# A change to a kernel

A Trainium2 kernel in raw Bass. Each change is traced through the code before it is run; then its result is given, and at the end why.

## The inputs

From the reference program:

~~~python
kernel_name = 'mk_decoder_postln_d1_seqx_r8_675d49'
~~~

The reference program's inputs, by name, type and shape:

~~~text
x: float32 [4, 256, 256]
itok_BxS_13_99985: int32 [4, 256]
ctx_2048: float32 [4, 256, 256]
L0_attn_q_proj: float32 [256, 256]
L0_attn_k_proj: float32 [256, 256]
L0_attn_v_proj: float32 [256, 256]
L0_attn_o_proj: float32 [256, 256]
L0_ffn_Wr: float32 [256, 4]
L0_ffn_br: float32 [4]
L0_ffn_Wg: float32 [4, 256, 1024]
L0_ffn_Wu: float32 [4, 256, 1024]
L0_ffn_Wd: float32 [4, 1024, 256]
~~~

## The kernel

This version passes the check below. Parts that the changes do not touch are left out, as marked.

~~~python
from contextlib import ExitStack
import numpy as np
import concourse.bass as bass
import concourse.mybir as mybir
F32, F16, BF16, I32, U8 = (mybir.dt.float32, mybir.dt.float16, mybir.dt.bfloat16, mybir.dt.int32,
                          mybir.dt.uint8)
ALU, ACT, AX = mybir.AluOpType, mybir.ActivationFunctionType, mybir.AxisListType
P = 128
B, S, D = 4, 256, 256
H, DK = 16, 16
E, F = 4, 1024
T = B * S
NT = T // P
# ... lines 14 to 16 left out
NS = NT + E - 1
NA = NT - TB
NSA = NA + E - 1
DENSE_AT = (3, 6)
assert NSA + TB == NS and len(DENSE_AT) == TB
# ... lines 22 to 27 left out
SLOT = 64
# ... lines 29 to 35 left out
W_SCALE = 256.0
# ... lines 37 to 52 left out
WARM_START, WARM_GAP = 30, 8
DOWN = 2 * NK * F
def build(nc, x_tok, xT, ids, wqkvT, woT, ctxT, Wr, br, Wf, out):
    ctx = ExitStack()
    with ctx:
# ... lines 58 to 68 left out
        X1 = sb("X1", [P, NT, ROW], F32)
# ... lines 70 to 72 left out
        before = sb("before", [P, P], F16)
# ... lines 74 to 84 left out
        ids_sb = sb("ids_sb", [P, NT], I32)
        ge = sb("ge", [P, E + 1, NT], F32)
# ... lines 87 to 89 left out
        over = sb("over", [P, E, NT], F32)
# ... lines 91 to 98 left out
        tile_i = sb("tile_i", [P, 2, NS], I32)
# ... lines 100 to 114 left out
        pick = sb("pick", [P, E, TB], F32)
        rstd = sb("rstd", [P, 2], F32)
        ARENA = 73504
        arena = sb("arena", [P, ARENA // 4], F32)
# ... lines 119 to 140 left out
        QT = [QT0, QT1, wf_hi[:, tail:tail + H * S].rearrange("p (h t) -> p h t", h=H)]
        KT = [KT0, KT1, wf_hi[:, tail + H * S:].rearrange("p (h t) -> p h t", h=PAIRS)]
        Vs = carve([NT, VROW], F32)
# ... lines 144 to 177 left out
        first_hi.append(carve([NF, P], F16))
        first_lo.append(carve([NF, P], F16))
        first_hi.append(h_hi)
        first_lo.append(h_lo)
# ... lines 182 to 186 left out
        sorted2 = nc.dram_tensor("sorted2", [NSA * P, ROW], F32, kind="Internal").ap()
# ... lines 188 to 193 left out
        const_z, const_r, const_s, const_m, const_q2, row_z, fillrow = (sem(n) for n in (
            "const_z", "const_r", "const_s", "const_m", "const_q2", "row_z", "fillrow"))
# ... lines 196 to 205 left out
        link_v, link_g = sem("link_v"), sem("link_g")
        oh_rdy, cnt_rdy, cnt_sb, pos_rdy, tile_rdy = (sem(n) for n in ("oh_rdy", "cnt_rdy", "cnt_sb", "pos_rdy", "tile_rdy"))
        scat2, scat3 = sem("scat2"), sem("scat3")
        scat_out = [sem(f"scat_out{i}") for i in range(2)]
        ld2 = [sem(f"ld2_{i}") for i in range(NSA)]
# ... lines 211 to 215 left out
        oT_last, oT_hi_last, oT_lo_last, id_rdy, pick_rdy, scat3_sent = (sem(n) for n in (
            "oT_last", "oT_hi_last", "oT_lo_last", "id_rdy", "pick_rdy", "scat3_sent"))
# ... lines 218 to 236 left out
        def stacked_at(step):
            return 2 * TB + step // 2 if step % 2 == 0 and 2 * TB + step // 2 < NT else None
        def projected_at(step):
            return 2 * TB + (step + 1) // 2 if step % 2 == 1 and 2 * TB + (step + 1) // 2 < NT else None
# ... lines 241 to 284 left out
        def _(sp):
# ... lines 286 to 296 left out
            for scratch, rows in ((sorted2, NSA * P), (sorted3, NR3)):
                sp.dma_start(scratch.rearrange("(n p) d -> p n d", p=P),
                             fill[:, :].unsqueeze(1).to_broadcast([P, rows // P, ROW])).then_inc(filled, 16)
            def load(n):
# ... lines 301 to 305 left out
                elif n >= NCH - LATE:
                    sp.wait_ge(res1, NT)
# ... lines 308 to 314 left out
            def max_rows(b):
                sp.wait_ge(mT_done, b + 1)
                if b == 0:
                    sp.wait_ge(const_z, 1)
                    sp.wait_ge(const_q2, 2)
                row = 3 * DK
                rows = QT[b % 3][row:row + 1, :, :].rearrange("o h (t k r) -> o k (h t) r", t=TB, r=32)
# ... lines 322 to 334 left out
            sp.wait_ge(scat2, 16 * NA)
# ... lines 336 to 343 left out
            for i in range(NS):
                row = sp.value_load(row_i[0:1, i:i + 1], min_val=0, max_val=NR3 - P)
# ... lines 346 to 349 left out
        def _(pool):
            g = nc.gpsimd
            links = [0]
            def link(ins):
                links[0] += 1
                ins.then_inc(link_g, 1)
                pool.wait_ge(link_g, links[0])
            g.iota(tiles[:, :], pattern=[[1, NS]], base=0, channel_multiplier=0,
                   allow_small_or_imprecise_dtypes=True)
            g.iota(steps[:, :], pattern=[[P, NS]], base=0, channel_multiplier=0,
                   allow_small_or_imprecise_dtypes=True)
            g.iota(region[:, :], pattern=[[T, E]], base=0, channel_multiplier=0,
                   allow_small_or_imprecise_dtypes=True)
            g.memset(cnt[:, :, :], 0.0)
            g.memset(reset[:, :, :], 1.0)
            g.memset(reset_e[:, :, :], 1.0)
            g.memset(ones[:, :].bitcast(F32), float(np.array([0x3C003C00], np.uint32).view(np.float32)[0]))
            g.memset(identH[:, :].bitcast(F32), 0.0)
            link(g.memset(before[:, :].bitcast(F32), 0.0))
            g.memset(reset[:, :, 0:1], 0.0)
            g.memset(reset_e[:, :, 0:1], 0.0)
            g.affine_select(out=before[:, :], in_=before[:, :], compare_op=ALU.is_ge, fill=1.0,
                            base=0, pattern=[[-1, P]], channel_multiplier=1).then_inc(const_r, 1)
            for j in range(2):
                g.memset(Qs[j][:, :, 3, :], 0.0)
                g.memset(Ks[j][:, :, 3, :], 0.0)
            link(g.affine_select(out=identH[:, :], in_=identH[:, :], compare_op=ALU.not_equal, fill=1.0,
                                 base=0, pattern=[[-1, P]], channel_multiplier=1))
            for j in range(2):
                last = g.memset(Ks[j][:, :, 3, 0:1], 1.0)
            last.then_inc(const_s, 1)
            g.memset(identB[:, :].bitcast(F32), 0.0)
            g.memset(Vs[:, :, 0:H * VW].rearrange("p t (h c) -> p t h c", c=VW)[:, :, :, DK], 1.0)
            g.memset(Vs[:, :, H * VW:VROW], 0.0)
            link(g.memset(maskS[:, :, :].bitcast(F32), 0.0))
            g.affine_select(out=identB[:, :], in_=identB[:, :], compare_op=ALU.not_equal, fill=1.0,
                            base=0, pattern=[[-1, P]], channel_multiplier=1)
            g.affine_select(out=maskS[:, :, :], in_=maskS[:, :, :], compare_op=ALU.is_ge, fill=NEG,
                            base=0, pattern=[[0, G], [-1, P]], channel_multiplier=1).then_inc(const_m, 1)
            g.memset(identF[:, :], 0.0)
            link(g.memset(maskT[:, :, :].bitcast(F32), 0.0))
            g.affine_select(out=identF[:, :], in_=identF[:, :], compare_op=ALU.not_equal, fill=1.0,
                            base=0, pattern=[[-1, P]], channel_multiplier=1)
# ... lines 393 to 398 stand in the diff
            g.memset(QT[1][0:SLOT, 1::2, :].bitcast(F32), 0.0).then_inc(const_q2, 1)
            pool.wait_ge(const_q2, 2)
            link(g.memset(fill[:, :], 0.0))
            g.memset(fill[:, D:D + 1], PAD_TOKEN).then_inc(fillrow, 1)
            g.memset(minus_half[:, :], -0.5)
            g.memset(X1[:, :, D + 1:D + 2], 0.0)
            link(g.iota(X1[:, :, D], pattern=[[P, NT]], base=0, channel_multiplier=1,
                        allow_small_or_imprecise_dtypes=True))
            def inv_std(var, n, out_sem):
                link(g.tensor_scalar(veps[:, 0:n], var, EPS, None, ALU.add))
                g.tensor_tensor(rstd[:, 0:n], veps[:, 0:n], minus_half[:, 0:n], ALU.pow).then_inc(out_sem, 1)
            def scatter2(b):
                for j in range(TB):
                    tt = TB * b + j
                    pool.wait_ge(x1_rdy, tt + 1)
                    g.indirect_dma_start(sorted2[:, :], bass.IndirectOffsetOnAxis(ap=pos_i[:, tt:tt + 1], axis=0),
                                         X1[:, tt, :], None, bounds_check=NSA * P - 1,
                                         oob_is_err=False).then_inc(scat2, 16)
            pool.wait_ge(st_rdy, 2 * NG)
            g.memset(QT[0][DK * 2:SLOT, 1::2, :].bitcast(F32), 0.0).then_inc(row_z, 1)
            pool.wait_ge(filled, 32)
            pool.wait_ge(pos_rdy, 1)
            for b in range(B - 1):
                pool.wait_ge(mv1, TB * (b + 1))
                inv_std(mv[:, :, 1], TB, rs1)
                if b == 1:
                    for j, at_ in enumerate(DENSE_AT):
                        g.tensor_copy(XS[:, at_, D:D + 2], X1[:, NA + j, D:D + 2]).then_inc(id_rdy, 1)
                scatter2(b)
            for j in range(TB):
                tt = NA + j
                pool.wait_ge(mv1, tt + 1)
                link(g.tensor_scalar(veps[:, j:j + 1], mv[:, j, 1:2], EPS, None, ALU.add))
                g.tensor_tensor(rstd[:, j:j + 1], veps[:, j:j + 1], minus_half[:, 0:1], ALU.pow).then_inc(rs1, 1)
            def inv_std2(i):
                pool.wait_ge(mv2, i + 1)
                link(g.tensor_scalar(veps[:, i % 2:i % 2 + 1], mv[:, i % 2, 1:2], EPS, None, ALU.add))
                g.tensor_tensor(rstd[:, i % 2:i % 2 + 1], veps[:, i % 2:i % 2 + 1], minus_half[:, 0:1],
                                ALU.pow).then_inc(rs2, 1)
# ... lines 438 to 467 left out
        def _(act):
            a = nc.scalar
            def split_hi(n):
                src, arrived, value = staged(n)
                act.wait_ge(arrived, value)
                if ORDER[n] < NCTX:
                    act.wait_ge(proj_v, NT)
                a.activation(chunk_dst(ORDER[n], True), src, ACT.Copy, scale=W_SCALE).then_inc(c_hi, 1)
# ... lines 476 to 479 left out
            def proj_hi(tt):
# ... lines 481 to 489 left out
                a.activation(Ks[j][:, :, 0:3:2, :], qk[:, 1].unsqueeze(2).to_broadcast(rep), ACT.Copy,
                             scale=1 / W_SCALE).then_inc(qkv_hi, 1)
                a.activation(Qs[j][:, :, 0:2, :], qk[:, 0].unsqueeze(2).to_broadcast(rep), ACT.Copy,
                             scale=1 / W_SCALE).then_inc(qkv_hi, 1)
                if tt < NT - 1:
                    value_copy(tt)
            def value_copy(tt):
                act.wait_ge(proj_v, tt + 1)
                a.activation(v_heads(tt)[:, :, 0:DK],
                             ps[:, bank_v(tt), 0:D].rearrange("p (h c) -> p h c", h=H), ACT.Copy,
                             scale=1 / W_SCALE).then_inc(qkv_hi, 1)
            def q_odds(tt):
                b, j = divmod(tt, TB)
                act.wait_ge(qT_rdy, tt + 1)
                a.activation(QT[b % 3][SLOT:P, 1::2, j * P:(j + 1) * P],
                             ps16(bank_qT(tt), slice(SLOT, P)).rearrange("p (h t) -> p h t", h=PAIRS),
                             ACT.Copy).then_inc(q_odd, 1)
            x_split(0)
            for k in range(NK):
                act.wait_ge(in_wqkv[k], 16)
                a.activation(wqkv_hi[:, k], wqkv_st[:, k], ACT.Copy, scale=W_SCALE).then_inc(w_hi, 1)
# ... lines 511 to 542 left out
            a.activation(wo_hi, wo_st, ACT.Copy, scale=W_SCALE).then_inc(w_hi, 1)
            n = 0
            for step in range(STEPS):
# ... lines 546 to 555 left out
                if b == 1 and g == 2:
                    value_copy(NT - 1)
# ... lines 558 to 582 left out
            for s in range(NS + LOGIT_LAG):
# ... lines 584 to 593 left out
                if k is not None:
# ... lines 595 to 597 left out
                    a.activation(sg_s, ps[:, 1, 0:D], ACT.Silu, scale=1 / W_SCALE).then_inc(sg2, 1)
                if j is not None:
                    split_hi(n)
                    n += 1
                    for half in range(2):
# ... lines 603 to 605 left out
                        a.activation(sg[:, half * 512:(half + 1) * 512], ps[:, (1, 7)[half], :], ACT.Silu,
                                     scale=1 / W_SCALE).then_inc(bsg, 1)
# ... lines 608 to 647 left out
            def silu(i, half):
# ... lines 649 to 651 left out
                a.activation(sg[:, half * 512:(half + 1) * 512], ps[:, 2 * half, :], ACT.Silu,
                             scale=1 / W_SCALE).then_inc(sg3, 1)
# ... lines 654 to 680 left out
        def _(dve):
            v = nc.vector
            links = [0]
            def link(ins):
                links[0] += 1
                ins.then_inc(link_v, 1)
                dve.wait_ge(link_v, links[0])
            def split_lo(n):
                dve.wait_ge(c_hi, n + 1)
                v.scalar_tensor_tensor(out=chunk_dst(ORDER[n], False), in0=staged(n)[0], scalar=W_SCALE,
                                       in1=chunk_dst(ORDER[n], True), op0=ALU.mult,
                                       op1=ALU.subtract).then_inc(c_lo, 1)
            def slot_tiles(which, n):
                link(v.tensor_tensor(over[:, :, :], run[:, :, n - 1:n].to_broadcast([P, E, NT]),
                                     steps[:, 0:NT].unsqueeze(1).to_broadcast([P, E, NT]), ALU.is_gt))
                link(v.reduce_sum(nt_e[:, :], over[:, :, :], AX.X))
                link(v.tensor_tensor_scan(end_e[:, :], reset[:, 0, 1:1 + E], nt_e[:, :], 0.0, ALU.mult, ALU.add))
                link(v.tensor_tensor(tile_ge[:, :, :], tiles[:, :].unsqueeze(2).to_broadcast([P, NS, E - 1]),
                                     end_e[:, 0:E - 1].unsqueeze(1).to_broadcast([P, NS, E - 1]), ALU.is_ge))
                link(v.reduce_sum(tile_e[:, :], tile_ge[:, :, :], AX.X))
                v.tensor_copy(tile_i[:, which, :], tile_e[:, :]).then_inc(tile_rdy, 1)
            def running():
                link(v.tensor_tensor_scan(run[:, :, :].rearrange("p e i -> p (e i)"),
                                          reset[:, :, :].rearrange("p e i -> p (e i)"),
                                          cnt[:, :, :].rearrange("p e i -> p (e i)"), 0.0, ALU.mult, ALU.add))
            def counts():
                dve.wait_ge(cnt_rdy, 1)
                v.tensor_copy(cum[:, 0:NA, :], ps[:, 7, 0:NA * E].rearrange("p (i e) -> p i e", e=E))
                v.tensor_copy(cnt[:, :, 0:NA], ps[:, 7, 256:256 + NA * E].rearrange("p (i e) -> p e i", e=E)
                              ).then_inc(cnt_sb, 1)
            def slots():
                link(v.tensor_tensor(base_e[:, :], end_e[:, :], nt_e[:, :], ALU.subtract))
                link(v.tensor_tensor(run[:, :, 0:NA], run[:, :, 0:NA], cnt[:, :, 0:NA], ALU.subtract))
                link(v.scalar_tensor_tensor(out=run[:, :, 0:NA], in0=base_e[:, :].unsqueeze(2).to_broadcast([P, E, NA]),
                                            scalar=float(P), in1=run[:, :, 0:NA], op0=ALU.mult, op1=ALU.add))
                link(v.tensor_tensor(where[:, 0:NA, :], cum[:, 0:NA, :],
                                     run[:, :, 0:NA].rearrange("p e i -> p i e"), ALU.add))
                link(v.tensor_tensor(where[:, 0:NA, :], where[:, 0:NA, :], oh[:, 0:NA, :], ALU.mult))
                link(v.reduce_sum(pos[:, 0:NA], where[:, 0:NA, :], AX.X))
                v.tensor_copy(pos_i[:, 0:NA], pos[:, 0:NA]).then_inc(pos_rdy, 1)
            def logits(part):
# ... lines 722 to 730 left out
                v.tensor_tensor(lg[:, r, :], lg[:, r, :], top[:, r].unsqueeze(2).to_broadcast([P, n, E]),
                                ALU.subtract).then_inc(lg_sb, 1)
            def top_expert(part):
# ... lines 734 to 737 left out
                link(v.tensor_tensor_scan(where[:, r, :].rearrange("p i e -> p (i e)"),
                                          reset_e[:, r, :].rearrange("p i e -> p (i e)"),
                                          ohf[:, r, :].rearrange("p i e -> p (i e)"), 0.0, ALU.mult, ALU.add))
                link(v.scalar_tensor_tensor(out=ohf[:, r, :], in0=where[:, r, :], scalar=1.0, in1=ohf[:, r, :],
                                            op0=ALU.is_equal, op1=ALU.mult))
                v.tensor_tensor(oh[:, r, :], ohf[:, r, :], valid[:, r].unsqueeze(2).to_broadcast([P, n, E]),
                                ALU.mult).then_inc(oh_rdy, 1)
            def top_weight(part):
                r = slice(*PARTS[part])
                dve.wait_ge(ex_rdy, part + 1)
                v.tensor_scalar(off[:, r], valid[:, r], -NOWHERE, NOWHERE, ALU.mult, ALU.add)
                link(v.reduce_sum(top[:, r], ex[:, r, :], AX.X))
                link(v.reciprocal(top[:, r], top[:, r]))
                v.tensor_scalar(XS[:, r, D + 1], top[:, r], 1 / W_SCALE, None, ALU.mult).then_inc(w_rdy, 1)
            def places(part):
                first, last = PARTS[part]
                r, n = slice(first, last), last - first
                dve.wait_ge(cnt_rdy, part + 2)
                dve.wait_ge(scat2, 16 * NA)
                v.tensor_copy(cnt[:, :, r], ps[:, PART_BANK[part], 256:256 + n * E].rearrange("p (i e) -> p e i", e=E))
                link(v.tensor_tensor(cum[:, r, :], ps[:, PART_BANK[part], 0:n * E].rearrange("p (i e) -> p i e", e=E),
                                     region[:, :].unsqueeze(1).to_broadcast([P, n, E]), ALU.add))
                running()
                link(v.tensor_tensor(cum[:, r, :], cum[:, r, :], cnt[:, :, r].rearrange("p e i -> p i e"),
                                     ALU.subtract))
                link(v.tensor_tensor(where[:, r, :], cum[:, r, :],
                                     run[:, :, r].rearrange("p e i -> p i e"), ALU.add))
                link(v.tensor_tensor(where[:, r, :], where[:, r, :], oh[:, r, :], ALU.mult))
                link(v.reduce_sum(pos[:, r], where[:, r, :], AX.X))
                v.tensor_tensor(pos_i[:, r], pos[:, r], off[:, r], ALU.add).then_inc(pos_rdy, 1)
            def tile_rows():
                link(v.tensor_scalar(jump[:, :], nt_e[:, :], float(-P), float(T), ALU.mult, ALU.add))
                link(v.tensor_tensor(tile_ge[:, :, :], tile_ge[:, :, :],
                                     jump[:, 0:E - 1].unsqueeze(1).to_broadcast([P, NS, E - 1]), ALU.mult))
                link(v.reduce_sum(tile_row[:, :], tile_ge[:, :, :], AX.X))
                v.tensor_tensor(row_i[:, :], tile_row[:, :], steps[:, :], ALU.add).then_inc(row_rdy, 1)
            dve.wait_ge(in_ids, 16)
            v.memset(ge[:, 0, :], 1.0)
            v.memset(ge[:, E, :], 0.0)
            for e in range(1, E):
                ins = v.tensor_scalar(ge[:, e, :], ids_sb[:, :], float(e * VOCAB_PART), None, ALU.is_ge)
# ... lines 779 to 786 stand in the diff
                v.tensor_tensor(xTv_lo[:, :, t], xT_st[:, :, t], xTv_hi[:, :, t], ALU.subtract).then_inc(x_lo, 1)
            x_low(0)
            for k in range(NK):
# ... lines 790 to 803 stand in the diff
                for lo, src, hi in ((
                        (Ks[j][:, :, 1, :], qk[:, 1], Ks[j][:, :, 0, :]),
                        (Qs[j][:, :, 2, :], qk[:, 0], Qs[j][:, :, 0, :]))):
                    dve.wait_ge(qkv_hi, 3 * tt + 2)
                    v.scalar_tensor_tensor(out=lo, in0=src, scalar=1 / W_SCALE, in1=hi,
                                           op0=ALU.mult, op1=ALU.subtract).then_inc(qkv_lo, 1)
            def stacks(tt):
                b, j = divmod(tt, TB)
                dve.wait_ge(kT_rdy, tt + 1)
                v.tensor_copy(KT[b % 3][:, :, j * P:(j + 1) * P],
                              ps16(bank_kT(tt)).rearrange("p (h t) -> p h t", h=PAIRS)).then_inc(kT_done, 1)
                dve.wait_ge(qT_rdy, tt + 1)
                v.tensor_copy(QT[b % 3][0:SLOT, 0::2, j * P:(j + 1) * P],
                              ps16(bank_qT(tt), slice(0, SLOT)).rearrange("p (h t) -> p h t", h=PAIRS)
                              ).then_inc(q_even, 1)
            def maxima(b, g, between=None):
                n = NG * b + g
                dst = Mn[b % 2].rearrange("p (h t) -> p t h", t=TB)[:, :, G * g:G * (g + 1)]
                if g == 0 and b >= 2:
                    dve.wait_ge(mT_done, b - 1)
                dve.wait_ge(s_rdy, 2 * n + 1)
                v.tensor_reduce(dst[:, 0], ps[:, 0, :].rearrange("p (a k) -> p a k", a=G),
                                AX.X, ALU.max, negate=True).then_inc(maxed, 1)
                if between is not None:
                    between()
                dve.wait_ge(s_rdy, 2 * n + 2)
                v.tensor_reduce(dst[:, 1],
                                ps[:, 1:3, :].rearrange("p c (a k) -> p a c k", a=G),
                                AX.XY, ALU.max, negate=True).then_inc(maxed, 1)
            def max_T(b):
                dve.wait_ge(maxed, 2 * NG * (b + 1))
                if b >= 2:
                    dve.wait_ge(m_row, 64 * (b - 1))
                v.transpose(mT[b % 2], Mn[b % 2]).then_inc(mT_done, 1)
            def outputs(b, qt):
                o = ps[:, back_bank(b, qt), :].rearrange("p (h c) -> p h c", c=HEAD)
                dve.wait_ge(oS_rdy, TB * b + qt + 1)
                link(v.reciprocal(Or[:, qt, :], o[:, :, DK]))
                if qt == 0 and b >= 1:
                    dve.wait_ge(oT_rdy, b)
                v.tensor_tensor(On[:, qt, :].rearrange("p (h c) -> p h c", c=DK), o[:, :, 0:DK],
                                Or[:, qt, :].unsqueeze(2).to_broadcast([P, H, DK]), ALU.mult).then_inc(o_norm, 1)
            def o_lo(b):
                dve.wait_ge(oT_hi, b + 1)
                if b >= 1:
                    dve.wait_ge(wo_rdy, TB * b)
                v.tensor_tensor(OT_lo, ps[:, out_bank(b), :].rearrange("p (j k t) -> p j k t", j=TB, k=NK), OT_hi,
                                ALU.subtract).then_inc(oT_lo, 1)
            def residual(b):
                for j in range(TB):
                    tt = TB * b + j
                    dve.wait_ge(wo_rdy, TB * (b + 1))
                    dve.wait_ge(in_xtok, 16)
                    v.scalar_tensor_tensor(out=X1[:, tt, 0:D], in0=ps[:, project_bank(b), j * D:(j + 1) * D],
                                           scalar=1 / W_SCALE, in1=X1[:, tt, 0:D], op0=ALU.mult, op1=ALU.add).then_inc(res1, 1)
            def stats1(b):
                for j in range(TB):
                    tt = TB * b + j
                    dve.wait_ge(res1, tt + 1)
                    v.bn_stats(st[:, j, :], X1[:, tt, 0:D]).then_inc(bn1, 1)
                for j in range(TB):
                    tt = TB * b + j
                    dve.wait_ge(bn1, tt + 1)
                    if b >= 1 and j == 0:
                        dve.wait_ge(rs1, b)
                    v.bn_aggr(mv[:, j, :], st[:, j, :]).then_inc(mv1, 1)
            def norm1(b):
                dve.wait_ge(rs1, b + 1)
                for j in range(TB):
                    tt = TB * b + j
                    dve.wait_ge(mv1, tt + 1)
                    v.tensor_scalar(X1[:, tt, 0:D], X1[:, tt, 0:D], mv[:, j, 0:1], rstd[:, j:j + 1],
                                    ALU.subtract, ALU.mult).then_inc(x1_rdy, 1)
            proj_lo(0)
            proj_lo(1)
            stacks(0)
            stacks(1)
            maxima(0, 0)
            proj_lo(2)
            maxima(0, 1)
            maxima(0, 2)
            maxima(0, 3)
            max_T(0)
            x_low(2)
            proj_lo(3)
# ... lines 889 to 894 stand in the diff
            v.scalar_tensor_tensor(out=wo_lo, in0=wo_st, scalar=W_SCALE, in1=wo_hi,
                                   op0=ALU.mult, op1=ALU.subtract).then_inc(w_lo, 1)
            n = 0
            for step in range(STEPS):
                b, g = divmod(step, NG)
                if step + AHEAD < STEPS and step != EARLY + 1:
                    if 1 <= b < B - 1 and g == 1:
                        maxima(*divmod(step + AHEAD, NG), between=lambda: outputs(b - 1, 0))
                    else:
                        maxima(*divmod(step + AHEAD, NG))
                if 1 <= b < B - 1 and g == 1:
                    outputs(b - 1, 1)
                elif b == B - 1 and g == 1:
                    outputs(b - 1, 0)
                    outputs(b - 1, 1)
                    norm1(b - 2)
                    o_lo(b - 1)
                if step == EARLY:
                    maxima(B - 1, NG - 1)
                    max_T(B - 1)
                if g == 2 and b + 1 < B - 1:
                    max_T(b + 1)
                if b >= 1:
                    if g == project_at(b):
                        residual(b - 1)
                        stats1(b - 1)
                    elif g == 1 and b == B - 2:
                        norm1(b - 2)
                    elif b == B - 1 and g == 3:
                        norm1(b - 1)
                if stacked_at(step) is not None:
                    stacks(stacked_at(step))
                for _ in range(min(1, ATT_LO[step])):
                    split_lo(n)
                    n += 1
                if b == B - 2 and g == 2:
                    o_lo(b - 1)
                for _ in range(ATT_LO[step] - 1):
                    split_lo(n)
                    n += 1
# ... lines 935 to 940 left out
            for j in range(TB):
# ... lines 942 to 944 left out
                v.tensor_tensor(OT_lo[:, j], ps[:, LAST_T[j], 0:D].rearrange("p (k t) -> p k t", k=NK), OT_hi[:, j],
                                ALU.subtract).then_inc(oT_lo_last, 1)
            def last_residual(j):
                tt = NT - TB + j
                dve.wait_ge(wo_rdy, tt + 1)
                v.scalar_tensor_tensor(out=X1[:, tt, 0:D], in0=ps[:, LAST_O[j], 0:D], scalar=1 / W_SCALE,
                                       in1=X1[:, tt, 0:D], op0=ALU.mult, op1=ALU.add).then_inc(res1, 1)
                dve.wait_ge(res1, tt + 1)
                v.bn_stats(st[:, j, :], X1[:, tt, 0:D]).then_inc(bn1, 1)
            def last_mean(j):
                tt = NT - TB + j
                dve.wait_ge(bn1, tt + 1)
                v.bn_aggr(mv[:, j, :], st[:, j, :]).then_inc(mv1, 1)
            def last_norm(j):
                dve.wait_ge(rs1, B + j)
                v.tensor_scalar(XS[:, DENSE_AT[j], 0:D], X1[:, NA + j, 0:D], mv[:, j, 0:1], rstd[:, j:j + 1],
                                ALU.subtract, ALU.mult).then_inc(x1_rdy, 1)
# ... lines 962 to 964 left out
            def dense_low(j, half):
                dve.wait_ge(bhhi, 2 * j + half + 1)
                v.tensor_tensor(h_lo[:, 4 * half:4 * half + 4], ps[:, (2, 7)[half], :].rearrange("p (k t) -> p k t", t=P),
                                h_hi[:, 4 * half:4 * half + 4], ALU.subtract).then_inc(bhlo, 1)
            inv = 1 / W_SCALE
            for s in range(NS + LOGIT_LAG):
# ... lines 971 to 977 left out
                if s < NS:
                    dve.wait_ge(a2hi, s + 1)
                    v.tensor_tensor(a_lo[s % 2], ps[:, 0, 0:D].rearrange("p (k t) -> p k t", k=NK),
                                    a_hi[s % 2], ALU.subtract).then_inc(a2lo, 1)
# ... lines 982 to 985 left out
                if k is not None:
# ... lines 987 to 989 left out
                    v.scalar_tensor_tensor(out=hh_s, in0=ps[:, 1, 0:D], scalar=inv, in1=sg_s,
                                           op0=ALU.mult, op1=ALU.mult).then_inc(h2, 1)
                if j is not None:
                    split_lo(n)
                    n += 1
                    dve.wait_ge(pick_rdy, 1)
                    for half in range(2):
# ... lines 997 to 999 left out
                        for e in (2 * half, 2 * half + 1):
                            last = v.scalar_tensor_tensor(
                                out=dense_h(j, e), in0=ps[:, (1, 7)[half], (e % 2) * D:(e % 2 + 1) * D],
                                scalar=pick[:, e, j:j + 1], in1=sg[:, e * D:(e + 1) * D], op0=ALU.mult, op1=ALU.mult)
# ... lines 1004 to 1006 left out
                if k is not None:
                    dve.wait_ge(h2hi, k + 1)
                    v.tensor_tensor(hs_lo, ps[:, 2, 0:D].rearrange("p (k t) -> p k t", k=NK),
                                    hs_hi, ALU.subtract).then_inc(h2lo, 1)
# ... lines 1011 to 1017 left out
                if 0 <= j < NS:
# ... lines 1019 to 1021 left out
                    v.scalar_tensor_tensor(out=res[j % 2], in0=ps[:, (3, 4)[j % 2], 0:D], scalar=inv,
                                           in1=XS[:, j, 0:D], op0=ALU.mult, op1=ALU.add).then_inc(r2, 1)
                i = s - 4
                if 0 <= i < NS:
                    dve.wait_ge(rs2, i + 1)
                    v.tensor_scalar(XS[:, i, 0:D], res[i % 2], mv[:, i % 2, 0:1], rstd[:, i % 2:i % 2 + 1],
                                    ALU.subtract, ALU.mult).then_inc(x2_rdy, 1)
# ... lines 1029 to 1038 left out
            slot_tiles(1, NS)
# ... lines 1040 to 1044 left out
            def x_lo3(i):
                dve.wait_ge(a3hi, i + 1)
                v.tensor_tensor(a_lo[i % 2], ps[:, 6, 0:D].rearrange("p (k t) -> p k t", k=NK),
                                a_hi[i % 2], ALU.subtract).then_inc(a3lo, 1)
            def gated(i, half):
# ... lines 1050 to 1054 left out
                v.scalar_tensor_tensor(out=hh[:, half * 512:(half + 1) * 512], in0=ps[:, 2 * half + 1, :], scalar=inv,
                                       in1=sg[:, half * 512:(half + 1) * 512],
                                       op0=ALU.mult, op1=ALU.mult).then_inc(h3, 1)
            def h_lo3(i, half):
                dve.wait_ge(h3hi, 2 * i + half + 1)
                hi, lo = h_of(i)
                v.tensor_tensor(lo[:, 4 * half:4 * half + 4],
                                hh[:, half * 512:(half + 1) * 512].rearrange("p (k t) -> p k t", t=P),
                                hi[:, 4 * half:4 * half + 4], ALU.subtract).then_inc(h3lo, 1)
            def statistics(i):
# ... lines 1065 to 1068 left out
                v.scalar_tensor_tensor(out=res[p], in0=ps[:, 7, 0:D], scalar=XS[:, i, D + 1:D + 2],
                                       in1=XS[:, i, 0:D], op0=ALU.mult, op1=ALU.add).then_inc(r3, 1)
# ... lines 1071 to 1075 left out
            def finish(i):
# ... lines 1077 to 1079 left out
                v.tensor_scalar(fin[p], res[p], mv[:, p, 0:1], rstd[:, p:p + 1],
                                ALU.subtract, ALU.mult).then_inc(f3, 1)
# ... lines 1082 to 1112 left out
        def _(pe):
            t = nc.tensor
            def count(bank, first, last):
                n = (last - first) * E
                onehot = oh[:, first:last, :].rearrange("p i e -> p (i e)")
                t.matmul(ps[:, bank, 0:n], before[:, :], onehot, start=True, stop=True)
# ... lines 1119 to 1124 left out
            def keep_warm(n, moving, bank=6):
                for _ in range(n):
                    t.matmul(ps[:, bank, 0:moving.shape[-1]], ones[:, :], moving, start=True, stop=True)
            pe.wait_ge(const_r, 1)
            pe.wait_ge(oh_rdy, 1)
            count(7, 0, NA)
            def qkv(tt):
# ... lines 1132 to 1136 left out
                if tt < NT - 1:
                    value_product(tt)
            def value_product(tt):
# ... lines 1140 to 1142 left out
                if tt == NT - 1:
# ... lines 1144 to 1161 left out
            def scores(b, g):
                n = NG * b + g
                q, k = QT[b % 3], KT[b % 3]
# ... lines 1165 to 1194 left out
            def scores_T(b, g):
                n = NG * b + g
                q, k = QT[b % 3], KT[b % 3]
# ... lines 1198 to 1218 left out
                if n >= 1:
                    pe.wait_ge(o_sb, n)
                for kt in range(TB):
                    for i in range(G):
                        at_ = (G * g + i) * VW
                        q = Pf[n % 2][:, 0:2, i * P:(i + 1) * P] if kt == 0 else Pf[n % 2][:, 2, i * P:(i + 1) * P]
                        last = t.matmul(ps[i * HEAD:(i + 1) * HEAD, 6, kt * P:S], Vs[:, TB * b + kt, at_:at_ + HEAD], q,
                                        start=kt == 0, stop=kt == TB - 1, tile_position=(0, i * HEAD))
                last.then_inc(av_rdy, 1)
            def out_S(b, qt):
                pe.wait_ge(o_sb, NG * (b + 1))
                if back_bank(b, qt) == 7:
                    if qt == 1:
                        pe.wait_ge(o_norm, TB * b + 1)
                    elif b == 0:
                        pe.wait_ge(q_even, NT - 1)
                        pe.wait_ge(q_odd, NT - 1)
                    else:
                        pe.wait_ge(res1, TB * b)
                elif b == B - 2:
                    pe.wait_ge(maxed, 2 * NG * B)
                for g in range(NG):
                    last = t.transpose(ps[:, back_bank(b, qt), g * P:(g + 1) * P],
                                       OS[(NG * b + g) % RINGO][:, qt * P:(qt + 1) * P], identF[:, :])
                last.then_inc(oS_rdy, 1)
            def out_T(b):
                pe.wait_ge(o_norm, TB * (b + 1))
                for j in range(TB):
                    for k in range(NK):
                        last = t.transpose(ps[:, out_bank(b), j * D + k * P:j * D + (k + 1) * P],
                                           On[:, j, k * P:(k + 1) * P], identF[:, :])
                last.then_inc(oT_rdy, 1)
            def out_project(b):
                pe.wait_ge(oT_lo, b + 1)
                if b == 0:
                    pe.wait_ge(w_lo, NK + 1)
                    pe.wait_ge(q_even, NT)
                    pe.wait_ge(q_odd, NT)
                for j in range(TB):
# ... lines 1258 to 1264 stand in the diff
            pe.wait_ge(cnt_sb, 1)
            qkv(1)
            stack_T(0)
            stack_T(1)
            pe.wait_ge(const_m, 1)
            scores(0, 0)
            pe.wait_ge(x_lo, 2)
            qkv(2)
            scores(0, 1)
            qkv(3)
# ... lines 1275 to 1291 stand in the diff
                    pe.wait_ge(const_m, 2)
                    pe.wait_ge(const_q2, 2)
                    for e in (kT_done, q_even, q_odd):
                        pe.wait_ge(e, 2 * TB)
                if step != 1:
                    scores_T(b, g)
                if b == B - 1 and g == 1:
                    out_S(b - 1, 0)
                    out_S(b - 1, 1)
                if b == B - 2 and g == 2:
                    out_T(b - 1)
                elif b == 1 and g == 2:
                    value_product(NT - 1)
                if step == 0:
                    scores(1, 0)
                    scores_T(0, 1)
                if step + AHEAD < STEPS and step != EARLY + 1:
                    scores(*divmod(step + AHEAD, NG))
                if 1 <= b < B - 1 and g == 1:
                    out_S(b - 1, 0)
                if b == B - 1 and g == project_at(b):
                    out_project(b - 1)
                if step >= 1:
                    values(step - 1)
                if 1 <= b < B - 1 and g == 1:
                    out_S(b - 1, 1)
                elif b == B - 1 and g == 1:
                    out_T(b - 1)
                if step == EARLY:
                    scores(B - 1, NG - 1)
                if 1 <= b < B - 1 and g == project_at(b):
                    out_project(b - 1)
                if stacked_at(step) is not None:
                    pe.wait_ge(maxed, 2 * (step + AHEAD) + 1)
                    stack_T(stacked_at(step))
                if projected_at(step) is not None:
                    pe.wait_ge(x_lo, projected_at(step) // TB + 1)
                    pe.wait_ge(maxed, 2 * (step + AHEAD) + 1)
                    qkv(projected_at(step))
                if b == 1 and g == 1:
                    out_T(b - 1)
            values(STEPS - 1)
            out_S(B - 1, 0)
            out_S(B - 1, 1)
            for j in range(TB):
                if j == 0:
                    pe.wait_ge(o_norm, TB * B - 1)
                    pe.wait_ge(res1, NT - TB)
                else:
                    pe.wait_ge(o_norm, TB * B)
                for k in range(NK):
                    last = t.transpose(ps[:, LAST_T[j], k * P:(k + 1) * P], On[:, j, k * P:(k + 1) * P], identF[:, :])
                last.then_inc(oT_last, 1)
            for j in range(TB):
                pe.wait_ge(oT_lo_last, j + 1)
                three(ps[:, LAST_O[j], 0:D], lambda k: OT_hi[:, j, k], lambda k: OT_lo[:, j, k],
                      lambda k: wo_hi[:, k], lambda k: wo_lo[:, k], NK).then_inc(wo_rdy, 1)
            def selected(w, k, expert):
                return w[:, bass.ds(expert * (NK * D) + k * D, D)]
            def every(w, half, k):
                return w[:, :].rearrange("p (e k d) -> p e k d", e=E, k=NK)[:, 2 * half:2 * half + 2, k, :]
            def dense_T(j, half):
                pe.wait_ge(bh, 2 * j + half + 1)
                for c in range(4):
                    rows = dense_h(j, 2 * half + c // NK)
# ... lines 1357 to 1363 stand in the diff
                    if k is not None:
                        pe.wait_ge(ld2[k], 16)
                    else:
                        pe.wait_ge(x1_rdy, NA + dense_of(s) + 1)
                    if s >= 1:
                        pe.wait_ge(a2lo, s)
                    for k in range(NK):
                        last = t.transpose(ps[:, 0, k * P:(k + 1) * P], XS[:, s, k * P:(k + 1) * P], identF[:, :])
                    last.then_inc(a2T, 1)
                i = s - 1
                k, j = (sorted_of(i), dense_of(i)) if 0 <= i < NS else (None, None)
                if k is not None or j is not None:
                    pe.wait_ge(a2lo, i + 1)
                    if i == 0:
                        pe.wait_ge(c_lo, CTX_AT + NCTX)
                    elif dense_of(i - 1) is None:
                        pe.wait_ge(h2, sorted_before(i))
                    else:
                        pe.wait_ge(bh, 2 * dense_before(i) - 1)
                if k is not None:
                    three(ps[:, 1, 0:D], lambda k: a_hi[i % 2][:, k], lambda k: a_lo[i % 2][:, k],
                          lambda c: selected(ctx_hi, c, experts[k]), lambda c: selected(ctx_lo, c, experts[k]),
                          NK).then_inc(z_rdy, 1)
                if j is not None:
                    for half in range(2):
                        if half == 1 and j >= 1:
                            pe.wait_ge(bhlo, 2 * j)
                        three(ps[:, (1, 7)[half], :].rearrange("p (e d) -> p e d", e=2),
                              lambda k: a_hi[i % 2][:, k], lambda k: a_lo[i % 2][:, k],
                              lambda c: every(ctx_hi, half, c), lambda c: every(ctx_lo, half, c),
                              NK).then_inc(bz, 1)
                i = s - 2
                k, j = (sorted_of(i), dense_of(i)) if 0 <= i < NS else (None, None)
                if i >= 1 and i < NS:
                    if dense_of(i - 1) is None:
                        pe.wait_ge(h2lo, sorted_before(i))
                    else:
                        pe.wait_ge(bhlo, 2 * dense_before(i) - 1)
                if k is not None:
                    pe.wait_ge(h2, k + 1)
# ... lines 1404 to 1411 left out
                if i == 1:
                    pe.wait_ge(res1, NT)
                elif i >= 2 and i < NS:
                    pe.wait_ge(r2, i - 1)
                if k is not None:
                    pe.wait_ge(h2lo, k + 1)
                    three(ps[:, (3, 4)[i % 2], 0:D], lambda k: hs_hi[:, k], lambda k: hs_lo[:, k],
                          lambda c: selected(ctx_hi, c, experts[k]), lambda c: selected(ctx_lo, c, experts[k]),
# ... lines 1420 to 1453 left out
            def expert_of(i):
                e = pe.value_load(tile_i[0:1, 1, i:i + 1], min_val=0, max_val=E - 1)
# ... lines 1456 to 1502 left out
            keep_warm(2 * WARM_GAP, wf_hi[:, 0:512])
            pe.wait_ge(tile_rdy, 2)
            bases = [expert_of(0)]
            pe.wait_ge(scat3, 16 * NS)
            keep_warm(WARM_GAP // 2 + 2, wf_hi[:, 0:512])
# ... lines 1508 to 1510 left out
            keep_warm(WARM_GAP // 2, wf_hi[:, 0:512], bank=4)
            for i in range(NS):
                pe.wait_ge(a3lo, i + 1)
                gate_up(i, 0, bases[i])
                if i + 1 < NS:
                    x_T3(i + 1)
                    bases.append(expert_of(i + 1))
# ... lines 1518 to 1525 left out
def kernel(x, itok_BxS_13_99985, ctx_2048, L0_attn_q_proj, L0_attn_k_proj, L0_attn_v_proj, L0_attn_o_proj,
# ... lines 1527 to 1538 left out
    arrays = {
        "x_tok": chunked(xf),
        "xT": chunked(xf.T),
        "ids": np.asarray(itok_BxS_13_99985).reshape(NT, P).T,
# ... lines 1543 to 1557 left out
~~~

## The check

Each version is built for the chip and then run in the instruction-level simulator with its race detector on. The run must end, and the outputs must be finite and agree with the reference within bounds. A version can fail by a data race, a semaphore race, a deadlock, NaN or inf, wrong values, a read of memory that it has not written, or a refusal by the build. The simulator fills memory that was never written with NaN and refuses most reads of bytes that still belong to an earlier tile.

## Change 1, to the kernel above

~~~diff
--- before.py
+++ after.py
@@ -393,6 +393,9 @@
             g.affine_select(out=maskT[:, :, :], in_=maskT[:, :, :], compare_op=ALU.is_ge, fill=NEG,
                             base=0, pattern=[[0, G], [1, P]], channel_multiplier=-1).then_inc(const_m, 1)
             pool.wait_ge(const_m, 2)
+            link(g.memset(QT[0][SLOT:P, 0::2, :].bitcast(F32), 0.0))
+            g.memset(QT[0][0:SLOT, 1::2, :].bitcast(F32), 0.0).then_inc(const_z, 1)
+            pool.wait_ge(const_z, 1)
             link(g.memset(QT[2][SLOT:P, 0::2, :].bitcast(F32), 0.0))
             g.memset(QT[2][0:SLOT, 1::2, :].bitcast(F32), 0.0).then_inc(const_q2, 1)
             link(g.memset(QT[1][SLOT:P, 0::2, :].bitcast(F32), 0.0))
@@ -779,8 +782,10 @@
             link(ins)
             v.tensor_tensor(oh[:, 0:NA, :].rearrange("p i e -> p e i"), ge[:, 0:E, 0:NA], ge[:, 1:E + 1, 0:NA],
                             ALU.subtract).then_inc(oh_rdy, 1)
-            link(v.tensor_tensor(pick[:, :, :], ge[:, 0:E, NA:NT], ge[:, 1:E + 1, NA:NT], ALU.subtract))
-            v.tensor_scalar(pick[:, :, :], pick[:, :, :], 1 / W_SCALE, None, ALU.mult).then_inc(pick_rdy, 1)
+            counts()
+            dve.wait_ge(cnt_sb, 1)
+            running()
+            slot_tiles(0, NA)
             def x_low(b):
                 dve.wait_ge(x_hi, b + 1)
                 t = slice(b * S, (b + 1) * S)
@@ -790,14 +795,7 @@
                 dve.wait_ge(w_hi, k + 1)
                 v.scalar_tensor_tensor(out=wqkv_lo[:, k], in0=wqkv_st[:, k], scalar=W_SCALE, in1=wqkv_hi[:, k],
                                        op0=ALU.mult, op1=ALU.subtract).then_inc(w_lo, 1)
-            counts()
-            v.memset(QT[0][SLOT:P, 0::2, :].bitcast(F32), 0.0)
-            v.memset(QT[0][0:SLOT, 1::2, :].bitcast(F32), 0.0).then_inc(const_z, 1)
             x_low(1)
-            dve.wait_ge(cnt_sb, 1)
-            running()
-            slot_tiles(0, NA)
-            slots()
             def proj_lo(tt):
                 j = tt % 2
                 qk = ps[:, bank_qk(tt), :].rearrange("p (s h c) -> p s h c", s=2, h=H)
@@ -889,6 +887,9 @@
             stacks(2)
             proj_lo(2 * TB)
             stacks(3)
+            link(v.tensor_tensor(pick[:, :, :], ge[:, 0:E, NA:NT], ge[:, 1:E + 1, NA:NT], ALU.subtract))
+            v.tensor_scalar(pick[:, :, :], pick[:, :, :], 1 / W_SCALE, None, ALU.mult).then_inc(pick_rdy, 1)
+            slots()
             x_low(3)
             maxima(1, 0)
             dve.wait_ge(w_hi, NK + 1)
@@ -1258,7 +1259,12 @@
                     last = three(ps[:, project_bank(b), j * D:(j + 1) * D], lambda k: OT_hi[:, j, k], lambda k: OT_lo[:, j, k],
                                  lambda k: wo_hi[:, k], lambda k: wo_lo[:, k], NK)
                     last.then_inc(wo_rdy, 1)
-            keep_warm(WARM_START, before[:, :])
+            keep_warm(WARM_START // 2, before[:, :])
+            pe.wait_ge(tile_rdy, 1)
+            experts = []
+            for k in range(NSA):
+                experts.append(pe.value_load(tile_i[0:1, 0, k:k + 1], min_val=0, max_val=E - 1))
+                keep_warm(WARM_START // 10, before[:, :])
             pe.wait_ge(x_lo, 1)
             pe.wait_ge(w_lo, NK)
             qkv(0)
@@ -1275,17 +1281,10 @@
             scores(0, 2)
             stack_T(2)
             scores(0, 3)
-            experts = []
-            def expert_numbers(n):
-                for k in range(len(experts), n):
-                    experts.append(pe.value_load(tile_i[0:1, 0, k:k + 1], min_val=0, max_val=E - 1))
-            pe.wait_ge(tile_rdy, 1)
-            expert_numbers(4)
             pe.wait_ge(x_lo, 3)
             pe.wait_ge(maxed, 2 * NG - 1)
             qkv(2 * TB)
             stack_T(3)
-            expert_numbers(NSA)
             for step in range(STEPS):
                 b, g = divmod(step, NG)
                 if step == 0:
@@ -1357,7 +1356,6 @@
                     last = t.transpose(ps[:, (2, 7)[half], c * P:(c + 1) * P], rows[:, (c % NK) * P:(c % NK + 1) * P],
                                        identF[:, :])
                 last.then_inc(bhT, 1)
-            expert_numbers(NSA)
             for s in range(NS + LOGIT_LAG):
                 if s < NS:
                     k = sorted_of(s)
~~~

### Trace

1. The diff, hunk by hunk.
 - Pool: two memsets of QT[0] are added, rows 64:128 of even heads (linked) and rows 0:64 of odd heads (`const_z` +1). Then comes `pool.wait_ge(const_z, 1)`.
 - DVE head: the two `pick` instructions leave. `counts()`, the `cnt_sb` wait, `running()` and `slot_tiles(0, NA)` arrive, touching bank 7, `cnt`, `cum`, `run`, `over`, `nt_e`, `end_e`, `tile_i` and `tile_rdy`.
 - DVE after the weight split: `counts()`, the DVE memsets of QT[0], the `cnt_sb` wait, `running()`, `slot_tiles` and `slots()` leave. `x_low(1)` stays.
 - DVE after `stacks(3)`: the `pick` pair and `slots()` arrive.
 - PE start: `keep_warm(30)` becomes `keep_warm(15)`, a wait on `tile_rdy` 1, then nine rounds of one `value_load` and `keep_warm(3)`.
 - PE later: `expert_numbers` and its three calls leave.

2. Sizes: T = 1024 and NT = 8. DENSE_AT has two entries, so TB = 2. Hence NA = 6, NSA = 9 and NS = 11. The load loop fills `experts` with nine values from `tile_i[0:1, 0, 0:9]`. The old code ended with the same nine (4, then up to NSA), so the count of live register values does not grow.

3. Could the earlier `counts()` deadlock? DVE waits `cnt_rdy` 1. PE reaches `count(7, 0, NA)` after `const_r` 1 and `oh_rdy` 1. `oh_rdy` is incremented by the `oh` subtraction just before `counts()`. `const_r` comes from Pool's first `affine_select`, which has only Pool links ahead of it. PE then waits `tile_rdy` 1, the last instruction of `slot_tiles(0, NA)`. That needs only `cnt_sb`, raised by DVE itself, and DVE links. Nothing there needs `x_low`, `qkv` or ACT. Lines 1119 to 1124, where `cnt_rdy` must be raised, are left out. The chain ends without a cycle.

4. What do the moved reads find? `running()` reads `reset` and `cnt`. `slot_tiles` reads `run`, `steps`, `tiles` and `reset`. Pool writes the iotas, `cnt` and `reset` before the instruction that raises `const_r`, which gates PE's count and through `cnt_rdy` gates DVE. That chain is unchanged by the move. DVE's own copies into `cum` and `cnt` are covered by `dve.wait_ge(cnt_sb, 1)`, which moved with them.

5. Bank 7 is read by `counts()` while PE goes on with `keep_warm`, whose default is `bank=6`. PE's next listed guard is `pe.wait_ge(cnt_sb, 1)` before `qkv(1)`. Is `qkv(0)` a collision, since its banks are on left-out lines? It follows `pe.wait_ge(tile_rdy, 1)` now, and `tile_rdy` follows `cnt_sb` in DVE's linked chain, so bank 7 has been read before `qkv(0)` starts. That is stricter than before.

6. `keep_warm` reads `ones` and `before`. `ones` precedes the linked `before` memset on Pool, and `before` itself is completed by the `const_r` instruction. Both are awaited at PE's start. Writes to bank 6 are 128 columns, as before, with fewer at the start (15 + 27 = 42 in all against 30).

7. `slots()` deferred: it reads `end_e`, `nt_e`, `run`, `cnt`, `cum` and `oh`. Between `slot_tiles(0, NA)` and its new place DVE runs `x_low`, the weight splits, `proj_lo`, `stacks`, `maxima`, `max_T` and the `pick` pair. The printed bodies write none of these names. The later rewriters, `top_expert`, `places` and `slot_tiles(1, NS)`, come after. `over` and `tile_e` are not read by `slots()`.

8. Who waits for `pos_rdy`? Pool does, with `pool.wait_ge(pos_rdy, 1)` ahead of the scatters and after `st_rdy` 2*NG and `filled` 32. Could DVE, before its new `slots()`, need something Pool gives only after that point? Ahead of it lie `max_T(0)` (`maxed` 8), `proj_lo(3)`, `proj_lo(4)`, `stacks(2)` and `stacks(3)`, fed by PE and ACT. Pool's later products, such as `rs1` and `id_rdy`, are first needed in `norm1` and beyond. There is no cycle.

9. `pick` deferred: it reads `ge[:, :, 6:8]`, written at the head under `link(ins)` and not rewritten in printed lines. Its in-place scale follows a link. The consumer waits `dve.wait_ge(pick_rdy, 1)` in the dense stage, far later.

10. Link counters: `link_v` and `link_g` waits use a Python count taken in program order, so moving calls renumbers them consistently. `const_z` rises once, on Pool only, so threshold 1 has one meeting increment. `const_q2` still reaches 2.

11. The QT[0] memsets on Pool: are the operands legal? They have the same form as the QT[2] ones: SBUF, partition starts 64 and 0, 256 fp16 columns viewed as 128 fp32. Their regions (64:128 even, 0:64 odd) are disjoint from `stacks` (0:64 even) and `q_odds` (64:128 odd), so running beside them does no harm. The `max_rows` DMA overwrites row 48 only after `sp.wait_ge(const_z, 1)`. The later Pool memset of rows 32:64 follows Pool's own `const_z` wait.

12. Does PE wait for the zeros before `scores(0, 0)`? Previously DVE's queue put them ahead of `stacks(0)`, so `q_even` could have covered them. Now `q_even` says nothing about Pool. The printed `pe.wait_ge(const_m, 1)` does not cover it either, since the memsets follow `pool.wait_ge(const_m, 2)`. The waits of `scores` lie in lines 1165 to 1194, left out. One printed hint: `max_rows` waits `const_z` explicitly although `mT_done`, a DVE increment after the old memsets, already came later. So this kernel names `const_z` even where queue order might have served. The point stays open, with no printed line showing the wait absent.

13. Could the earlier memset strike bytes in use? QT0's carving is left out. The old memsets came after the `w_hi` waits, the new ones only after `const_m`. QT0 would have to share bytes with a staging buffer still being read, and no printed line shows that.

14. Removed names: the printed lines keep no call of `expert_numbers`. `experts` is defined before its readers in the `selected` lambdas. Rewriting `tile_i[:, 1]` later leaves row 0 alone.

15. Weighing: the routing chain, the PE loads, `slots` and `pick` are ordered by `cnt_rdy`, `tile_rdy`, `pos_rdy` and `pick_rdy`. The riskiest new access is PE's read of QT[0] beside Pool's zeroing. For the DMA the line `sp.wait_ge(const_z, 1)` closes it; for PE the deciding line is unseen. If it fails, a data race there is the likeliest form. The forecast is a pass.

Verdict before the run: it passes the check (chance of passing: 70 in 100).

### Result

The version failed with a data race.

~~~text
RaceCondition: Single-core race (core 0)
READ(arena) without proper synchronization with prior op WRITE(arena) which is Pool instruction #35, but this READ is only synchronized with Pool instructions through #30.
Prior Instruction I-354 :  PL Memset wait:S[const_m]>=2 out=[dt.float32@arena_set+1182720:[[18376, 64], [256, 8], [1, 128]]] mode=Const constant=0  update:S[link_g]++1
Current Instruction I-2329 :  PE Matmult out=[dt.float32@ps_set:[[4096, 128], [1, 128]]] in=[dt.float16@arena_set+17408:[[36752, 128], [1, 128]], dt.float16@arena_set+13312:[[36752, 128], [1, 128]]] start_tensor_calc=False stop_tensor_calc=False tile_size=(128, 128) tile_position=(0, 0) 
~~~

## Why change 1 failed

Another version passed the same check. Against the failing version:

~~~diff
--- before.py
+++ after.py
@@ -1273,6 +1273,7 @@
             stack_T(0)
             stack_T(1)
             pe.wait_ge(const_m, 1)
+            pe.wait_ge(const_z, 1)
             scores(0, 0)
             pe.wait_ge(x_lo, 2)
             qkv(2)
~~~

The rule comes from the message, and the Trainium skill's big-picture page agrees: engines run in parallel and only semaphores order them.

The blamed write starts at float 1182720 = 64 × 18376 + 6656, so at partition 64, fp16 column 13312. Its step of 256 floats is two heads of 256 tokens. That is `QT[0][SLOT:P, 0::2, :]`, the first memset moved to Pool. The Matmult reads 128 partitions at column 13312, head 0 of QT[0], so it is likely in `scores(0, 0)`.

Before the change DVE did the zeroing ahead of `stacks(0)` in its own queue, so PE's dependence on `stacks(0)`, likely through `q_even`, covered the zeros too. Now Pool writes them after `pool.wait_ge(const_m, 2)`, while PE has only `pe.wait_ge(const_m, 1)`. The message finds PE ordered with Pool through #30, and the write is #35.

The repair's `pe.wait_ge(const_z, 1)` before `scores(0, 0)` is a cure: `const_z` rises on the second memset, and the first is completed by `link` before it. The second memset had the same gap, though the message names only the first.

A chip could be harmed: scores over rows not yet zeroed would take stale arena bytes. Whether Pool would lose that race in practice is not run.

The trace in hindsight. Step 12 reached the place, correctly set aside `const_m` and `q_even`, then left the point open, and step 15 counted it as a pass. It took SP's explicit `const_z` wait in `max_rows` as a hint that PE waits as well. That assumed a wait which PE had no need of while DVE did the zeroing.

The printed code pointed the other way. For the buffers Pool already zeroed, PE has its own `pe.wait_ge(const_q2, 2)` at the call site, separate from the loop over `kT_done, q_even, q_odd`. `max_rows` names `const_q2` beside `const_z`, so an SP wait stands next to a PE wait only for the Pool-written pair. The diff moves QT[0] into the same position and adds no PE wait for `const_z`.

Step 11 is right that the memsets are disjoint from `stacks` and `q_odds`, but that concerns writers only; the matmul reads all 128 partitions. The recounted sizes (NA 6, NSA 9, NS 11, 42 warm matmuls) hold.

To carry over. When an initialising write moves to another engine, list every reader that was covered by the old engine's later increments, and check that each is ordered behind the new engine's write, for instance by a wait on its semaphore or through a chain of waits. A wait made for one reader, here SP's on `const_z`, does not by itself order another, here PE in `scores(0, 0)`.
